# A change to a kernel

A Trainium2 kernel in raw Bass. Each change is traced through the code before it is run; then its result is given, and at the end why.

## The inputs

From the reference program:

~~~python
kernel_name = 'mk_flamingo_gated_d1_seqx_r8_2be15c'
~~~

The reference program's inputs, by name, type and shape:

~~~text
x: float32 [8, 128, 128]
ctx_1024: float32 [8, 128, 128]
g_xattn: float32 [1]
g_ffn: float32 [1]
L0_xattn_Wq: float32 [128, 128]
L0_xattn_bq: float32 [128]
L0_xattn_Wkv: float32 [128, 256]
L0_xattn_bkv: float32 [256]
L0_xattn_Wout: float32 [128, 128]
L0_xattn_bout: float32 [128]
L0_ffn_Wg: float32 [8, 128]
L0_ffn_W1: float32 [8, 512, 128]
L0_ffn_b1: float32 [8, 512]
L0_ffn_Wo: float32 [128, 256]
L0_ffn_bo: float32 [128]
~~~

## The kernel

This version passes the check below. Parts that the changes do not touch are left out, as marked.

~~~python
import concourse.bass as bass
from concourse import mybir
from contextlib import ExitStack
def flamingo_gated_block(nc, x, cT, pack1, wqkv, pack2, w1t, w1s, out):
    fp32, fp32r, u32 = mybir.dt.float32, mybir.dt.float32r, mybir.dt.uint32
    ALU, ACT, AX = mybir.AluOpType, mybir.ActivationFunctionType, mybir.AxisListType
    P, T, D = x.shape
    NH = 16
    HD = D // NH
    NG = 4
    HG = NH // NG
    GP = P // NG
# ... lines 13 to 15 left out
    LN_EPS, TOP_EPS = 1e-5, 1e-9
    T0 = 2
    RB = 4
    NP = T // 2
# ... lines 20 to 22 left out
    with es:
        def sb(name, shape, dt=fp32):
            return es.enter_context(nc.sbuf_tensor(name, shape, dt))
        def sem(name):
            return es.enter_context(nc.semaphore(name))
        xs = sb("xs", [P, T, D])
# ... lines 29 to 31 left out
        wproj = sb("wproj", [D, 3 * D])
        w1 = sb("w1", [D, NE, H2])
        w1l = sb("w1l", [D, NE, H2])
        ident = pk1[:, 0:128]
        head_mask = pk1[:, 128:132]
        row_mask = pk1[:, 132:136]
        bqc, bkc, bvc = pk1[:, 136:137], pk1[:, 137:138], pk1[:, 138:139]
        gates = pk1[:, 139:141]
        wout = pk2[:, 0:128]
        wo_in = pk2[:, 128:384]
        boutb = pk2[:, 384:512]
        bob = pk2[:, 512:640]
        wg_in = pk2[:, 640:648]
        wg_last = pk2[:, 648:656]
        iota8 = pk2[:, 656:664]
        ones_r = sb("ones_r", [P, P], fp32r)
        idle = sb("idle", [P, 512], mybir.dt.bfloat16)
        half_pow = sb("half_pow", [P, T])
        tanh_g = sb("tanh_g", [P, 2])
        wqs = sb("wqs", [D, D])
        bqs = sb("bqs", [D, 1])
        bvl = sb("bvl", [D, P])
        wout_t = sb("wout_t", [D, D])
        woT = sb("woT", [P, 2, D])
        wgT = sb("wgT", [D, NE])
        bob_t = sb("bob_t", [P, D])
        bout_t = sb("bout_t", [P, D])
        stats = sb("stats", [P, T, 6])
# ... lines 60 to 65 stand in the diff
        qk_lo = sb("qk_lo", [D, 2, 2, 2 * P], fp32r)
        q_hi_m = sb("q_hi_m", [D, 2, HG, P], fp32r)
# ... lines 68 to 77 left out
        x1 = sb("x1", [P, T, D])
        stats2 = sb("stats2", [P, 2, 6])
# ... lines 80 to 85 stand in the diff
        x_lo = sb("x_lo", [D, T, P], fp32r)
        lg = sb("lg", [P, T, NE])
# ... lines 88 to 103 left out
        w_hi = sb("w_hi", [D, NE, H2], fp32r)
# ... lines 105 to 113 left out
        ps = es.enter_context(nc.psum_tensor("ps", [P, 8, 512], fp32))
        MXB, SCB, PVB, QKB, AB, VEB = 0, 2, 4, 5, 6, 7
# ... lines 116 to 118 left out
        out_stored = [sem(f"out_stored{n}") for n in range(2)]
        pack1_loaded = sem("pack1_loaded")
# ... lines 121 to 127 stand in the diff
        pe_scores = sem("pe_scores")
        pe_values = sem("pe_values")
# ... lines 130 to 133 left out
        pe_xn2_turned = sem("pe_xn2_turned")
        pe_logits = sem("pe_logits")
        pe_hidden = sem("pe_hidden")
# ... lines 137 to 143 stand in the diff
        act_values = sem("act_values")
        act_attended = sem("act_attended")
        act_xn2 = sem("act_xn2")
        act_logits = sem("act_logits")
        act_router_exp = sem("act_router_exp")
        act_w1_high = sem("act_w1_high")
# ... lines 150 to 153 left out
        dve_v_zeroed = sem("dve_v_zeroed")
        dve_variances = sem("dve_variances")
# ... lines 156 to 162 stand in the diff
        dve_qk_low = sem("dve_qk_low")
        dve_maxima = sem("dve_maxima")
        dve_max_masked = sem("dve_max_masked")
# ... lines 166 to 172 stand in the diff
        dve_part_sums = sem("dve_part_sums")
        dve_gated_sums = sem("dve_gated_sums")
        dve_result = sem("dve_result")
        pool_constants = sem("pool_constants")
        pool_v_ones = sem("pool_v_ones")
# ... lines 178 to 184 stand in the diff
        pool_bias_residual = sem("pool_bias_residual")
        pool_residual = sem("pool_residual")
        block = es.enter_context(nc.Block())
        def bc(ap, n):
            return ap.unsqueeze(2).to_broadcast([ap.shape[0], ap.shape[1], n])
        def rep(ap, n):
# ... lines 191 to 196 stand in the diff
            flat = v_pad[:, :, :].rearrange("p b c -> p (b c)")
# ... lines 198 to 204 stand in the diff
        ROUTE = {EARLY: (2,), EARLY + 1: (3,), EARLY + 2: (4, 5), EARLY + 3: (6,), EARLY + 4: (7,), EARLY + 5: (8,),
                 EARLY + 6: (9, 10), EARLY + 7: (11,)}
        ROUTE_STAGES = 12
        steps = range(-3, T + 3)
        @block.sync
# ... lines 210 to 216 stand in the diff
                sp.dma_start(w1[:, 2 * n:2 * n + 2, :], w1t[:, 2 * n:2 * n + 2, :]).then_inc(w1_loaded[n], 16)
                sp.dma_start(w1l[:, 2 * n:2 * n + 2, :], w1s[:, 2 * n:2 * n + 2, :]).then_inc(w1_loaded[n], 16)
            for t in range(T):
                sp.wait_ge(dve_result, t + 1)
                sp.dma_start(out[t], y[:, t % 2, :]).then_inc(out_stored[t % 2], 16)
            for n in range(2):
                sp.wait_ge(out_stored[n], 16 * (T // 2))
        @block.gpsimd
        def _(pool):
            nc.gpsimd.memset(half_pow[:, :], -0.5).then_inc(pool_constants, 1)
            nc.gpsimd.memset(neg_max[:, :, :], 0.0).then_inc(pool_constants, 1)
            nc.gpsimd.memset(xn2[:, :, D - 1:D], 1.0).then_inc(pool_constants, 1)
            pool.wait_ge(pool_constants, 1)
            def inverse_deviation(n):
# ... lines 231 to 240 stand in the diff
                    pool.wait_ge(pack1_loaded, 16)
                pool.wait_ge(act_qk_high, 2 * p + 1)
                if t >= 2:
                    pool.wait_ge(pe_max_scores, 2 * (t - 1))
                nc.gpsimd.tensor_tensor(k_hi_m[:, t % 2], rep(qk_hi[:, p % 2, 1, c:c + P].bitcast(fp32), HG),
                                        bc(head_mask, P), ALU.mult).then_inc(pool_k_masked, 1)
            def queries_masked(t):
# ... lines 248 to 250 left out
                pool.wait_ge(act_qk_high, 2 * p + 2)
                nc.gpsimd.tensor_tensor(q_hi_m[:, t % 2], rep(qk_hi[:, p % 2, 0, c:c + P].bitcast(fp32), HG),
                                        bc(head_mask, P), ALU.mult).then_inc(pool_q_masked, 1)
                pool.wait_ge(dve_qk_low, 2 * p + 1)
                nc.gpsimd.tensor_tensor(q_lo_m[:, t % 2], rep(qk_lo[:, p % 2, 0, c:c + P].bitcast(fp32), HG),
                                        bc(head_mask, P), ALU.mult).then_inc(pool_q_masked, 1)
            def w1_centred(e):
                pool.wait_ge(w1_loaded[e // 2], 32)
                nc.gpsimd.tensor_tensor(w1[:, e, :], w1[:, e, :], w1l[:, e, :],
                                        ALU.subtract).then_inc(pool_w1_centred, 1)
            def w1_low(e):
                pool.wait_ge(act_w1_high, e + 1)
                nc.gpsimd.tensor_tensor(w_lo[:, e, :], w1[:, e, :], w_hi[:, e, :].bitcast(fp32),
                                        ALU.subtract).then_inc(pool_w1_low, 1)
            def expert_added(t, e):
# ... lines 266 to 268 left out
                nc.gpsimd.tensor_tensor(gacc[:, t % 2, :], gacc[:, t % 2, :], gl[:, e - 1, :],
                                        ALU.add).then_inc(pool_experts_added, 1)
# ... lines 271 to 276 stand in the diff
                                        ALU.mult).then_inc(pool_bias_residual, 1)
                pool.wait_ge(pool_bias_residual, 2 * b + 1)
                nc.gpsimd.tensor_tensor(x1[:, t:t + RB, :], x1[:, t:t + RB, :], bo_share[:, :, :],
                                        ALU.add).then_inc(pool_bias_residual, 1)
# ... lines 281 to 302 stand in the diff
                        expert_added(0, e)
            for t in range(T):
                if t == RB:
                    bias_residual(1)
                for e in range(4 if t == 0 else 1, NE - 2 if t < T - 1 else LAST_ADDED + 1):
# ... lines 308 to 313 stand in the diff
                act.wait_ge(pe_scores, 2 * t + half + 1)
                if t >= 2:
                    act.wait_ge(pe_values, 2 * (t - 2) + half + 1)
                nc.scalar.activation(probs[:, t % 2, 2 * half:2 * half + 2, :], ps[:, SCB:SCB + 2, :],
                                     ACT.Exp).then_inc(act_probs, 1)
            def logits_out(t):
                act.wait_ge(pe_logits, t + 1)
                nc.scalar.copy(lg[:, t, :], ps[:, AB, 0:NE]).then_inc(act_logits, 1)
            def router_exp(b):
                act.wait_ge(dve_routed, ROUTE_STAGES * b + 2)
# ... lines 324 to 338 stand in the diff
                    act.wait_ge(dve_v_zeroed, 1)
                if p >= 2:
                    act.wait_ge(pe_values, 4 * (p - 1))
                nc.scalar.copy(v_heads(4 * (p % 2), 4)[:, :, :, 0:HD],
                               ps[:, AB, 0:2 * P].rearrange("p (b k c) -> p b k c", b=4,
                                                            c=HD)).then_inc(act_v, 1)
            def sigmoid(n):
                if n >= 3:
                    act.wait_ge(dve_gated, 2 * (n - 2))
                for k, e in enumerate(((0, 2),) if n < LAST else ((0, 1), (1, 2))):
                    act.wait_ge(pe_hidden, n + 1 + k)
                    b = 2 * (n % 3)
                    nc.scalar.activation(sig[:, n % 3, e[0]:e[1], :], ps[:, b + e[0]:b + e[1], HH:H2],
                                         ACT.Sigmoid).then_inc(act_sigmoids, 1)
            def hidden_out(t):
# ... lines 354 to 356 left out
                nc.scalar.copy(gT[:, t % 2, :, :], ps[:, 6, 0:2 * P]).then_inc(act_gated, 1)
# ... lines 358 to 397 stand in the diff
                    if t >= 2:
                        act.wait_ge(pe_attention_out, t - 1)
                    nc.scalar.copy(attT[:, t % 2, :], ps[:, AB, 0:P]).then_inc(act_attended, 1)
                if on(i - 2):
                    t = i - 2
# ... lines 403 to 409 stand in the diff
                    sigmoid(0)
                if i == T:
                    sigmoid(3)
                if i == T + 1:
                    sigmoid(5)
                if i == T + 2:
                    sigmoid(6)
            for n in range(EARLY, T * PAIRS):
                sigmoid(n)
# ... lines 419 to 424 left out
        def _(dve):
# ... lines 426 to 430 left out
            def statistics(n):
                tiles = range(GROUPS[n], GROUPS[n + 1])
                dve.wait_ge(x_loaded[n > 0], 16)
                for t in tiles:
                    last = nc.vector.bn_stats(stats[:, t, :], xs[:, t, :])
                link(last)
                for t in tiles:
                    last = nc.vector.bn_aggr(mv[:, t, :], stats[:, t, :])
                link(last)
# ... lines 440 to 449 stand in the diff
                dve.wait_ge(act_qk_high, 2 * (p + 1))
# ... lines 451 to 457 stand in the diff
                dve.wait_ge(pe_max_scores, 2 * t + half + 1)
                if half == 0 and t >= 2:
                    dve.wait_ge(pe_maxima_turned, t - 1)
                if half == 0 and t == 0:
                    dve.wait_ge(pool_constants, 3)
                nm = neg_max[:, t % 2, :].rearrange("p (g c) -> p g c", g=NG)
                nc.vector.tensor_reduce(nm[:, 2 * half:2 * half + 2, 0:HG],
                                        ps[:, MXB:MXB + 2, :].rearrange("p g (r j) -> p g r j", r=HG),
                                        AX.X, ALU.max, negate=True).then_inc(dve_maxima, 1)
            def route(b, stages):
                t0 = RB * b
                L = lg[:, t0:t0 + RB, :]
                for k in stages:
                    if k > 0:
                        dve.wait_ge(dve_routed, ROUTE_STAGES * b + k)
                    if k == 0:
                        dve.wait_ge(act_logits, t0 + RB)
                        last = nc.vector.tensor_reduce(lmax[:, :], L, AX.X, ALU.max)
                    elif k == 1:
                        last = nc.vector.tensor_tensor(lsub[:, :, :], L, bc(lmax[:, :], NE), ALU.subtract)
                    elif k == 2:
                        dve.wait_ge(act_router_exp, b + 1)
                        if b:
                            link(nc.vector.tensor_scalar(lsub[:, :, :], pe8[:, :, :], -1.0, 1.0, ALU.mult, ALU.add))
                            link(nc.vector.reciprocal(lsub[:, :, :], lsub[:, :, :]))
                            link(nc.vector.tensor_tensor(pe8[:, :, :], pe8[:, :, :], lsub[:, :, :], ALU.mult))
                        last = nc.vector.tensor_reduce(psum8[:, :], pe8[:, :, :], AX.X, ALU.add)
                    elif k == 3:
                        last = nc.vector.reciprocal(prec8[:, :], psum8[:, :])
                    elif k == 4:
                        last = nc.vector.tensor_tensor(pr8[:, :, :], pe8[:, :, :], bc(prec8[:, :], NE), ALU.mult)
                    elif k == 5:
                        for n in range(RB):
                            last = nc.vector.max(top8[:, n, :], pr8[:, n, :])
                    elif k == 6:
                        for n in range(RB):
                            nc.vector.max_index(idx8[:, n, :], top8[:, n, :], pr8[:, n, :])
                        last = nc.vector.tensor_tensor(s2[:, :], top8[:, :, 0], top8[:, :, 1], ALU.add)
                    elif k == 7:
                        nc.vector.tensor_copy(idxf[:, :, :], idx8[:, :, 0:2])
                        last = nc.vector.tensor_scalar(s2[:, :], s2[:, :], TOP_EPS, None, ALU.add)
                    elif k == 8:
                        for n in range(2):
                            nc.vector.tensor_tensor(eq8[:, n, :, :], rep(iota8, RB), bc(idxf[:, :, n], NE),
                                                    ALU.is_equal)
                        last = nc.vector.reciprocal(r2[:, :], s2[:, :])
                    elif k == 9:
                        last = nc.vector.tensor_tensor(w2[:, :, :], top8[:, :, 0:2], bc(r2[:, :], 2), ALU.mult)
                    elif k == 10:
                        nc.vector.tensor_tensor(scomb[:, t0:t0 + RB], w2[:, :, 0], w2[:, :, 1], ALU.add)
                        for n in range(2):
                            last = nc.vector.tensor_tensor(eq8[:, n, :, :], eq8[:, n, :, :], bc(w2[:, :, n], NE),
                                                           ALU.mult)
                    else:
                        last = nc.vector.tensor_tensor(comb[:, t0:t0 + RB, :], eq8[:, 0, :, :], eq8[:, 1, :, :],
                                                       ALU.add)
                    last.then_inc(dve_routed, 1)
            def gated(n):
# ... lines 516 to 518 left out
                for e in (2 * (n % PAIRS), 2 * (n % PAIRS) + 1):
# ... lines 520 to 531 left out
                    nc.vector.scalar_tensor_tensor(dst, ps[:, 2 * (n % 3) + e % 2, 0:HH], comb[:, t, e:e + 1],
                                                   sig[:, n % 3, e % 2, :], ALU.mult,
                                                   ALU.mult).then_inc(dve_gated, 1)
                    if n == LAST and e == NE - 2:
                        dve.wait_ge(pool_experts_added, (NE - 3) * t + LAST_ADDED)
                        dve.wait_ge(dve_part_sums, T)
                        nc.vector.tensor_tensor(gb[:, :], gb[:, :], gacc[:, t % 2, :],
                                                ALU.add).then_inc(dve_part_sums, 1)
                if n == LAST - 1 or (n < LAST and n % PAIRS == PAIRS - 1):
                    dve.wait_ge(dve_gated, 2 * (n + 1))
                    nc.vector.tensor_tensor(gb[:, :], gl[:, e - 2, :], gl[:, e - 1, :],
                                            ALU.add).then_inc(dve_part_sums, 1)
            def experts_sum(t):
                if t >= 2:
                    dve.wait_ge(pe_gated_turned, t - 1)
                if t < T - 1:
                    dve.wait_ge(dve_part_sums, t + 1)
                    dve.wait_ge(pool_experts_added, (NE - 3) * (t + 1))
                    nc.vector.tensor_tensor(gsum[:, t % 2, :], gb[:, :], gacc[:, t % 2, :],
                                            ALU.add).then_inc(dve_gated_sums, 1)
                else:
                    dve.wait_ge(dve_part_sums, T + 1)
                    link(nc.vector.tensor_tensor(gb[:, :], gb[:, :], gl[:, NE - 3, :], ALU.add))
                    dve.wait_ge(dve_gated, NE * T)
                    nc.vector.tensor_tensor(gsum[:, t % 2, :], gb[:, :], gl[:, NE - 2, :],
                                            ALU.add).then_inc(dve_gated_sums, 1)
            def result(t):
# ... lines 559 to 563 left out
                nc.vector.tensor_tensor(y[:, t % 2, :], ps[:, 7, 0:D], x1[:, t, :], ALU.add).then_inc(dve_result, 1)
# ... lines 565 to 594 stand in the diff
                    if t == 0:
                        dve.wait_ge(pool_residual, 1)
                    nc.vector.tensor_tensor(x1[:, t, :], ps[:, VEB, 0:D], x1[:, t, :], ALU.add).then_inc(dve_x1, 1)
                    dve.wait_ge(dve_x1, t + 1)
                    link(nc.vector.bn_stats(stats2[:, t % 2, :], x1[:, t, :]))
# ... lines 600 to 607 stand in the diff
                    route(0, range(2, 8))
                if i == 0:
# ... lines 610 to 615 stand in the diff
                    o = ps[:, VEB, 0:2 * P].rearrange("p (k c) -> p k c", c=GP)[:, :, 0:2 * (HD + 1)].rearrange(
# ... lines 617 to 621 left out
                    nc.vector.tensor_tensor(att[:, t % 2, :].rearrange("p (k h c) -> p k h c", h=2, c=HD),
                                            o[:, :, :, 0:HD],
                                            rd.unsqueeze(3).to_broadcast([P, NH // 2, 2, HD]),
                                            ALU.mult).then_inc(dve_attended, 1)
                if on(i + 1):
# ... lines 627 to 630 left out
                    nc.vector.tensor_tensor(max_m[:, t % 2, :, :], rep(ps[:, VEB, 0:P], HG), bc(row_mask, P),
# ... lines 632 to 640 stand in the diff
                if i == T:
# ... lines 642 to 661 stand in the diff
                    gated(0)
# ... lines 663 to 671 left out
            for n in range(EARLY, T * PAIRS):
# ... lines 673 to 679 left out
                elif n % PAIRS == PAIRS - 1 and EARLY < n < LAST:
# ... lines 681 to 684 left out
        @block.tensor
# ... lines 686 to 705 stand in the diff
                last.then_inc(pe_v_projected, 1)
            def max_scores(t, half):
                n = 2 * t + half
                p, c = t // 2, P * (t % 2)
                if half == 0:
                    pe.wait_ge(act_qk_high, 2 * (p + 1))
                    pe.wait_ge(pool_k_masked, t + 1)
                if n >= 1:
                    pe.wait_ge(dve_maxima, n)
                for g in (2 * half, 2 * half + 1):
                    r = slice(GP * g, GP * (g + 1))
                    last = mm(ps[:, MXB + g % 2, :], qk_hi[r, p % 2, 0, c:c + P], k_hi_m[r, t % 2, :, :], start=True,
                              stop=True)
                last.then_inc(pe_max_scores, 1)
            def scores(t, half):
# ... lines 721 to 724 left out
                if half == 0:
                    pe.wait_ge(pool_q_masked, 2 * (t + 1))
                    pe.wait_ge(dve_qk_low, 2 * (p + 1))
                    if t == 0:
                        pe.wait_ge(dve_ones, 1)
                gs = [(ps[:, SCB + g % 2, :], slice(GP * g, GP * (g + 1))) for g in (2 * half, 2 * half + 1)]
                for o, r in gs:
                    mm(o, qk_hi[r, p % 2, 1, c:c + P], q_hi_m[r, t % 2, :, :], start=True, stop=False)
                for o, r in gs:
                    mm(o, qk_hi[r, p % 2, 1, c:c + P], q_lo_m[r, t % 2, :, :], start=False, stop=False)
                for o, r in gs:
                    mm(o, qk_lo[r, p % 2, 1, c:c + P], q_hi_m[r, t % 2, :, :], start=False, stop=False)
                if half == 0:
                    pe.wait_ge(dve_max_masked, t + 1)
                for o, r in gs:
                    last = mm(o, ones_r[r, :], max_m[r, t % 2, :, :], start=False, stop=True)
                last.then_inc(pe_scores, 1)
            def weighted(t, half):
                pe.wait_ge(act_probs, 2 * t + half + 1)
                if half == 0:
                    pe.wait_ge(act_v, t // 2 + 1)
# ... lines 746 to 749 left out
                for gp in range(2):
                    for r in range(HG):
                        last = mm(ps[GP * r:GP * (r + 1), PVB, P * gp:P * (gp + 1)], v_slot(t, half, HG * gp + r),
                                  probs[:, t % 2, 2 * half + gp, P * r:P * (r + 1)], start=(half == 0 and gp == 0),
# ... lines 754 to 762 stand in the diff
                if j == 0:
                    pe.wait_ge(dve_x_low, t + 1)
# ... lines 765 to 774 left out
                for e in (2 * j, 2 * j + 1):
                    o = ps[:, 2 * (n % 3) + e % 2, :]
                    mm(o, x_hi[:, t, :], w_hi[:, e, :], start=True, stop=False)
                    mm(o, x_hi[:, t, :], w_lo[:, e, :], start=False, stop=False)
                    last = mm(o, x_lo[:, t, :], w_hi[:, e, :], start=False, stop=True)
                    if n == LAST and e % 2 == 0:
                        last.then_inc(pe_hidden, 1)
# ... lines 782 to 787 stand in the diff
                    last = mm(ps[:, 7, 0:D], gT[:, t % 2, k, :], woT[:, k, :], start=(k == 0), stop=(k == 1))
                last.then_inc(pe_ffn_out, 1)
            def turn(t):
                pe.wait_ge(dve_gated_sums, t + 1)
                if t == 0:
                    pe.wait_ge(act_logits, T)
                else:
                    pe.wait_ge(act_gated, t)
# ... lines 796 to 817 stand in the diff
                    if on(i):
                        pe.wait_ge(dve_max_masked, i + 1)
                    mm(ps[:, VEB, 0:D], attT[:, t % 2, :], wout_t[:, :], start=True,
                       stop=True).then_inc(pe_attention_out, 1)
                if on(i - 1):
# ... lines 823 to 842 stand in the diff
                    t = i - 1
# ... lines 844 to 848 left out
                    for k in range(2):
                        last = nc.tensor.transpose(ps[:, VEB, P * k:P * (k + 1)],
                                                   o_sb[:, t % 2, P * k:P * (k + 1)], ident)
                    last.then_inc(pe_values_turned, 1)
                if on(i):
                    weighted(i, 0)
                if on(i + 1):
                    t = i + 1
                    pe.wait_ge(dve_maxima, 2 * (t + 1))
                    if t == 1:
                        pe.wait_ge(dve_bout_scaled, 1)
# ... lines 860 to 879 stand in the diff
                if i == T:
                    experts(3)
                if on(i - 2):
                    t = i - 2
                    if on(i - 1):
# ... lines 885 to 891 stand in the diff
                if i == T + 1:
# ... lines 893 to 903 left out
def kernel(**inputs):
# ... lines 905 to 909 left out
    T, P, D = x.shape
# ... lines 911 to 933 left out
    w1t = W1.transpose(2, 0, 1).copy()
    w1t[127] = b1
    w1s = np.broadcast_to(W1[:, :, 127][None], (D, NE, H2)).copy()
# ... lines 937 to 953 left out
~~~

## The check

Each version is built for the chip and then run in the instruction-level simulator with its race detector on. The run must end, and the outputs must be finite and agree with the reference within bounds. A version can fail by a data race, a semaphore race, a deadlock, NaN or inf, wrong values, a read of memory that it has not written, or a refusal by the build. The simulator fills memory that was never written with NaN and refuses most reads of bytes that still belong to an earlier tile. The race detector takes semaphore waits and drains, with what follows from them, as order. Queue order serves between TensorE's matmuls and transposes, except in the row-tile case below; on another engine it does not order a compute instruction's write after an earlier compute instruction's read, whatever the distance. It also counts as data races, when nothing orders them, two engines on one PSUM bank and 32-partition quadrant, reads included; two matmuls from different row tiles of one tiling mode into one bank and quadrant; and two Pool instructions in which different Q7 cores both read or both write the same 16 partitions, the cores being counted from each operand's start partition. A wait on an engine's compute instruction covers its earlier compute instructions. Most reads of SBUF or PSUM bytes last written under another tensor's name are refused, padding included.

## Change 1, to the kernel above

~~~diff
--- before.py
+++ after.py
@@ -60,6 +60,7 @@
         mv = sb("mv", [P, T, 2])
         var_eps = sb("var_eps", [P, T])
         rstd = sb("rstd", [P, T])
+        shift = sb("shift", [P, T])
         xn = sb("xn", [P, 4, D])
         xT = sb("xT", [D, 2, 2 * P])
         qk_hi = sb("qk_hi", [D, 2, 2, 2 * P], fp32r)
@@ -80,6 +81,7 @@
         mv2 = sb("mv2", [P, 2, 2])
         var2 = sb("var2", [P, 2])
         rstd2 = sb("rstd2", [P, 2])
+        shift2 = sb("shift2", [P, 2])
         xn2 = sb("xn2", [P, 2, D])
         xn2T = sb("xn2T", [D, 2, P])
         x_hi = sb("x_hi", [D, T, P], fp32r)
@@ -121,7 +123,8 @@
         pack2_loaded = sem("pack2_loaded")
         wqkv_loaded = sem("wqkv_loaded")
         pe_xn_turned = sem("pe_xn_turned")
-        pe_projected = sem("pe_projected")
+        pe_keys = sem("pe_keys")
+        pe_queries = sem("pe_queries")
         pe_v_projected = sem("pe_v_projected")
         pe_max_scores = sem("pe_max_scores")
         pe_maxima_turned = sem("pe_maxima_turned")
@@ -137,7 +140,11 @@
         pe_gated_turned = sem("pe_gated_turned")
         pe_ffn_out = sem("pe_ffn_out")
         act_tanh = sem("act_tanh")
+        act_xn = sem("act_xn")
         act_xT = sem("act_xT")
+        act_normed2 = sem("act_normed2")
+        act_out_weights = sem("act_out_weights")
+        act_ffn_weights = sem("act_ffn_weights")
         act_qk_high = sem("act_qk_high")
         act_v = sem("act_v")
         act_probs = sem("act_probs")
@@ -156,7 +163,7 @@
         dve_wq_scaled = sem("dve_wq_scaled")
         dve_bq_scaled = sem("dve_bq_scaled")
         dve_ones = sem("dve_ones")
-        dve_out_weights = sem("dve_out_weights")
+        dve_v_bias = sem("dve_v_bias")
         dve_bout_scaled = sem("dve_bout_scaled")
         dve_ffn_weights = sem("dve_ffn_weights")
         dve_xn = sem("dve_xn")
@@ -166,7 +173,6 @@
         dve_attended = sem("dve_attended")
         dve_x1 = sem("dve_x1")
         dve_variance2 = sem("dve_variance2")
-        dve_xn2 = sem("dve_xn2")
         dve_x_low = sem("dve_x_low")
         dve_routed = sem("dve_routed")
         dve_gated = sem("dve_gated")
@@ -178,7 +184,9 @@
         pool_rstd = sem("pool_rstd")
         pool_k_masked = sem("pool_k_masked")
         pool_q_masked = sem("pool_q_masked")
+        pool_shift = sem("pool_shift")
         pool_rstd2 = sem("pool_rstd2")
+        pool_shift2 = sem("pool_shift2")
         pool_w1_centred = sem("pool_w1_centred")
         pool_w1_low = sem("pool_w1_low")
         pool_experts_added = sem("pool_experts_added")
@@ -191,6 +199,10 @@
             return ap.unsqueeze(1).to_broadcast([ap.shape[0], n, ap.shape[1]])
         def on(t):
             return 0 <= t < T
+        def queries_bank(p):
+            return SCB + 1 if p == 0 else QKB
+        def xn_bank(p):
+            return PVB if p == 0 else QKB
         def v_heads(b, n):
             return v_pad[:, b:b + n, 0:256].rearrange("p b (k c) -> p b k c", c=GP)
         def v_slot(t, half, k):
@@ -198,7 +210,8 @@
             at = (t % 4) * 2 * VB + 256 * half + GP * k
             return flat[:, at:at + GP]
         GROUPS = (0, T0, 2 * T0, T)
-        FILL = (16, 4, 8, 4)
+        FILL = (12, 4, 8, 6)
+        REST = 3
         LAST = T * PAIRS - 1
         LAST_ADDED = 3
         EARLY = 7
@@ -210,7 +223,6 @@
         def _(sp):
             sp.dma_start(xs[:, 0:T0], x[:, 0:T0]).then_inc(x_loaded[0], 16)
             sp.dma_start(pk1[:, :], pack1).then_inc(pack1_loaded, 16)
-            sp.dma_start(wproj[:, :], wqkv).then_inc(wqkv_loaded, 16)
             sp.dma_start(xs[:, T0:T], x[:, T0:T]).then_inc(x_loaded[1], 16)
             sp.dma_start(pk2[:, :], pack2).then_inc(pack2_loaded, 16)
             for n in range(PAIRS):
@@ -231,10 +243,13 @@
                 g = slice(GROUPS[n], GROUPS[n + 1])
                 pool.wait_ge(dve_variances, n + 1)
                 nc.gpsimd.tensor_tensor(rstd[:, g], var_eps[:, g], half_pow[:, g], ALU.pow).then_inc(pool_rstd, 1)
+                if n:
+                    pool.wait_ge(pool_rstd, n + 1)
+                    nc.gpsimd.scalar_tensor_tensor(shift[:, g], mv[:, g, 0], -1.0, rstd[:, g], ALU.mult,
+                                                   ALU.mult).then_inc(pool_shift, 1)
             inverse_deviation(0)
             pool.wait_ge(dve_v_zeroed, 1)
             nc.gpsimd.memset(v_heads(0, 8)[:, :, :, HD:HD + 1], 1.0).then_inc(pool_v_ones, 1)
-            inverse_deviation(1)
             def keys_masked(t):
                 p, c = t // 2, P * (t % 2)
                 if t == 0:
@@ -271,6 +286,8 @@
             def bias_residual(b):
                 t = RB * b
                 pool.wait_ge(dve_routed, ROUTE_STAGES * (b + 1))
+                if b == 0:
+                    pool.wait_ge(act_ffn_weights, 2)
                 if b:
                     pool.wait_ge(pool_bias_residual, 2 * b)
                 nc.gpsimd.tensor_tensor(bo_share[:, :, :], rep(bob_t[:, :], RB), bc(scomb[:, t:t + RB], D),
@@ -281,22 +298,29 @@
             for i in steps:
                 if on(i + 1):
                     queries_masked(i + 1)
-                if i == 0:
-                    pool.wait_ge(dve_bout_scaled, 1)
-                    nc.gpsimd.tensor_tensor(x1[:, :, :], xs[:, :, :], rep(bout_t[:, :], T),
-                                            ALU.add).then_inc(pool_residual, 1)
+                if on(i):
+                    w1_centred(i)
+                if on(i + 2):
+                    keys_masked(i + 2)
+                if i == -2:
+                    inverse_deviation(1)
+                if i == -1:
+                    inverse_deviation(2)
                 if on(i - 2):
                     t = i - 2
                     pool.wait_ge(dve_variance2, t + 1)
                     nc.gpsimd.tensor_tensor(rstd2[:, t % 2:t % 2 + 1], var2[:, t % 2:t % 2 + 1],
                                             half_pow[:, 0:1], ALU.pow).then_inc(pool_rstd2, 1)
-                if on(i + 2):
-                    keys_masked(i + 2)
-                if i == -2:
-                    inverse_deviation(2)
+                    pool.wait_ge(pool_rstd2, t + 1)
+                    nc.gpsimd.scalar_tensor_tensor(shift2[:, t % 2:t % 2 + 1], mv2[:, t % 2, 0:1], -1.0,
+                                                   rstd2[:, t % 2:t % 2 + 1], ALU.mult,
+                                                   ALU.mult).then_inc(pool_shift2, 1)
                 if on(i):
-                    w1_centred(i)
                     w1_low(i)
+                if i == 0:
+                    pool.wait_ge(dve_bout_scaled, 1)
+                    nc.gpsimd.tensor_tensor(x1[:, :, :], xs[:, :, :], rep(bout_t[:, :], T),
+                                            ALU.add).then_inc(pool_residual, 1)
                 if i == T:
                     bias_residual(0)
                     for e in range(1, 4):
@@ -308,6 +332,7 @@
                     expert_added(t, e)
         @block.scalar
         def _(act):
+            act.dma_start(wproj[:, :], wqkv).then_inc(wqkv_loaded, 16)
             act.dma_start(cts[:, 0:T0], cT[:, 0:T0]).then_inc(ctx_loaded[0], 16)
             act.dma_start(cts[:, T0:T], cT[:, T0:T]).then_inc(ctx_loaded[1], 16)
             def exp(t, half):
@@ -324,15 +349,27 @@
                 nc.scalar.activation(pe8[:, :, :], lsub[:, :, :],
                                      ACT.Sigmoid if b else ACT.Exp).then_inc(act_router_exp, 1)
             def high_parts(p):
-                act.wait_ge(pe_projected, p + 1)
                 if p == 0:
+                    act.wait_ge(pe_keys, 1)
                     act.wait_ge(pack1_loaded, 16)
-                    act.wait_ge(dve_bq_scaled, 1)
+                else:
+                    act.wait_ge(pe_queries, p + 1)
                 if p >= 2:
                     act.wait_ge(pe_scores, 4 * (p - 1))
-                for k in (1, 0):
-                    nc.scalar.activation(qk_hi[:, p % 2, k, :], ps[:, QKB, 2 * k * P:2 * (k + 1) * P], ACT.Identity,
-                                         bias=(bqs[:, :], bkc)[k]).then_inc(act_qk_high, 1)
+                nc.scalar.activation(qk_hi[:, p % 2, 1, :], ps[:, QKB, 2 * P:4 * P], ACT.Identity,
+                                     bias=bkc).then_inc(act_qk_high, 1)
+                if p == 0:
+                    act.wait_ge(pe_queries, 1)
+                    act.wait_ge(dve_bq_scaled, 1)
+                nc.scalar.activation(qk_hi[:, p % 2, 0, :], ps[:, queries_bank(p), 0:2 * P], ACT.Identity,
+                                     bias=bqs[:, :]).then_inc(act_qk_high, 1)
+            def normalized(t):
+                if t in GROUPS:
+                    act.wait_ge(pool_shift, GROUPS.index(t))
+                if t >= 4:
+                    act.wait_ge(pe_xn_turned, t // 2 - 1)
+                nc.scalar.activation(xn[:, t % 4, :], xs[:, t, :], ACT.Identity, bias=shift[:, t:t + 1],
+                                     scale=rstd[:, t:t + 1]).then_inc(act_xn, 1)
             def values_in(p):
                 act.wait_ge(pe_v_projected, p + 1)
                 if p == 0:
@@ -358,40 +395,62 @@
             for i in steps:
                 if on(i):
                     exp(i, 0)
+                if i % 2 == 0 and on(i + 2):
+                    high_parts((i + 2) // 2)
+                    values_in((i + 2) // 2)
+                if i % 2 == 1 and on(i + 3):
+                    p = (i + 3) // 2
+                    act.wait_ge(pe_xn_turned, p + 1)
+                    if p >= 2:
+                        act.wait_ge(pe_queries, p - 1)
+                    nc.scalar.copy(xT[:, p % 2, :], ps[:, xn_bank(p), 0:2 * P]).then_inc(act_xT, 1)
                 if on(i - 1):
                     t = i - 1
                     act.wait_ge(pe_values, 2 * (t + 1))
                     if t >= 2:
                         act.wait_ge(pe_values_turned, t - 1)
                     nc.scalar.copy(o_sb[:, t % 2, :], ps[:, PVB, 0:2 * P]).then_inc(act_values, 1)
+                if i == T:
+                    sigmoid(1)
                 if on(i - 3):
                     logits_out(i - 3)
-                if i == T:
-                    sigmoid(1)
-                if i % 2 == 0 and on(i + 2):
-                    high_parts((i + 2) // 2)
-                    values_in((i + 2) // 2)
                 if i == -2:
+                    normalized(2)
+                    normalized(3)
                     nc.scalar.activation(tanh_g[:, :], gates, ACT.Tanh).then_inc(act_tanh, 1)
+                if i == -1:
+                    act.wait_ge(pack2_loaded, 16)
+                    act.wait_ge(act_tanh, 1)
+                    nc.scalar.activation(wout_t[:, :], wout, ACT.Copy,
+                                         scale=tanh_g[:, 0:1]).then_inc(act_out_weights, 1)
+                    nc.scalar.activation(woT[:, :, :].rearrange("p k d -> p (k d)"), wo_in, ACT.Copy,
+                                         scale=tanh_g[:, 1:2]).then_inc(act_ffn_weights, 1)
+                    nc.scalar.activation(bob_t[:, :], bob, ACT.Copy,
+                                         scale=tanh_g[:, 1:2]).then_inc(act_ffn_weights, 1)
+                if i >= 0 and on(i + 4):
+                    normalized(i + 4)
                 if on(i):
+                    act.wait_ge(pool_w1_centred, i + 1)
+                    nc.scalar.copy(w_hi[:, i, :], w1[:, i, :]).then_inc(act_w1_high, 1)
                     exp(i, 1)
                 if i == T - 2:
                     router_exp(0)
                 if i == T - 1:
                     nc.scalar.activation(table[:, :], tanh_g[:, 0:1], ACT.Sigmoid)
-                if on(i):
-                    act.wait_ge(pool_w1_centred, i + 1)
-                    nc.scalar.copy(w_hi[:, i, :], w1[:, i, :]).then_inc(act_w1_high, 1)
                 if i == T:
                     sigmoid(2)
                 if i == T + 1:
                     sigmoid(4)
-                if i % 2 == 1 and on(i + 3):
-                    p = (i + 3) // 2
-                    act.wait_ge(pe_xn_turned, p + 1)
-                    if p >= 2:
-                        act.wait_ge(pe_projected, p - 1)
-                    nc.scalar.copy(xT[:, p % 2, :], ps[:, QKB, 0:2 * P]).then_inc(act_xT, 1)
+                if on(i - 2):
+                    t = i - 2
+                    act.wait_ge(pool_shift2, t + 1)
+                    if t == 0:
+                        act.wait_ge(pool_constants, 3)
+                    if t >= 2:
+                        act.wait_ge(pe_xn2_turned, t - 1)
+                    nc.scalar.activation(xn2[:, t % 2, 0:D - 1], x1[:, t, 0:D - 1], ACT.Identity,
+                                         bias=shift2[:, t % 2:t % 2 + 1],
+                                         scale=rstd2[:, t % 2:t % 2 + 1]).then_inc(act_normed2, 1)
                 if on(i - 1):
                     t = i - 1
                     act.wait_ge(pe_attended_turned, t + 1)
@@ -403,7 +462,6 @@
                     act.wait_ge(pe_xn2_turned, t + 1)
                     if t >= 2:
                         act.wait_ge(pe_logits, t - 1)
-                        act.wait_ge(dve_x_low, t - 1)
                     nc.scalar.copy(xn2T[:, t % 2, :], ps[:, AB, 0:P]).then_inc(act_xn2, 1)
                     nc.scalar.copy(x_hi[:, t, :], ps[:, AB, 0:P]).then_inc(act_xn2, 1)
                 if i == T - 1:
@@ -440,10 +498,8 @@
                 nc.vector.tensor_scalar(var_eps[:, tiles[0]:tiles[-1] + 1], mv[:, tiles[0]:tiles[-1] + 1, 1],
                                         LN_EPS, None, ALU.add).then_inc(dve_variances, 1)
             def normalized(t):
-                if t in GROUPS:
-                    dve.wait_ge(pool_rstd, 1 + GROUPS.index(t))
-                if t >= 4:
-                    dve.wait_ge(pe_xn_turned, t // 2 - 1)
+                if t == 0:
+                    dve.wait_ge(pool_rstd, 1)
                 nc.vector.tensor_scalar(xn[:, t % 4, :], xs[:, t, :], mv[:, t, 0:1], rstd[:, t:t + 1],
                                         ALU.subtract, ALU.mult).then_inc(dve_xn, 1)
             def low_parts(p):
@@ -451,7 +507,8 @@
                 if p >= 2:
                     dve.wait_ge(pe_scores, 4 * (p - 1))
                 for k in range(2):
-                    nc.vector.scalar_tensor_tensor(qk_lo[:, p % 2, k, :], ps[:, QKB, 2 * k * P:2 * (k + 1) * P],
+                    nc.vector.scalar_tensor_tensor(qk_lo[:, p % 2, k, :],
+                                                   ps[:, (queries_bank(p), QKB)[k], 2 * k * P:2 * (k + 1) * P],
                                                    (bqs[:, :], bkc)[k], qk_hi[:, p % 2, k, :].bitcast(fp32),
                                                    ALU.add, ALU.subtract).then_inc(dve_qk_low, 1)
             def maxima(t, half):
@@ -565,30 +622,25 @@
             nc.vector.memset(idle[:, :], 0.0).then_inc(dve_idle_zeroed, 1)
             nc.vector.memset(v_pad[:, :, :], 0.0).then_inc(dve_v_zeroed, 1)
             statistics(0)
+            normalized(0)
+            normalized(1)
             dve.wait_ge(wqkv_loaded, 16)
             nc.vector.tensor_scalar(wqs[:, :], wproj[:, 0:D], SCALE, None, ALU.mult).then_inc(dve_wq_scaled, 1)
-            normalized(0)
-            normalized(1)
             dve.wait_ge(pack1_loaded, 16)
             nc.vector.tensor_scalar(bqs[:, :], bqc, SCALE, None, ALU.mult).then_inc(dve_bq_scaled, 1)
+            statistics(1)
             nc.vector.tensor_scalar(ones_r[:, :], ident, 0.0, 1.0, ALU.mult, ALU.add).then_inc(dve_ones, 1)
+            dve.wait_ge(dve_ones, 1)
+            nc.vector.tensor_scalar(bvl[:, :], ones_r[:, :].bitcast(fp32), bvc, None, ALU.mult).then_inc(dve_v_bias, 1)
             dve.wait_ge(dve_bq_scaled, 1)
             for i in steps:
+                if on(i - 3):
+                    t = i - 3
+                    dve.wait_ge(act_xn2, 2 * (t + 1))
+                    nc.vector.tensor_tensor(x_lo[:, t, :], ps[:, AB, 0:P], x_hi[:, t, :].bitcast(fp32),
+                                            ALU.subtract).then_inc(dve_x_low, 1)
                 if on(i + 1):
                     maxima(i + 1, 0)
-                if i == 0:
-                    dve.wait_ge(pack2_loaded, 16)
-                    dve.wait_ge(act_tanh, 1)
-                    nc.vector.tensor_scalar(wout_t[:, :], wout, tanh_g[:, 0:1], None,
-                                            ALU.mult).then_inc(dve_out_weights, 1)
-                    nc.vector.tensor_scalar(bvl[:, :], ones_r[:, :].bitcast(fp32), bvc, None,
-                                            ALU.mult).then_inc(dve_out_weights, 1)
-                if i == 1:
-                    nc.vector.tensor_scalar(woT[:, :, :].rearrange("p k d -> p (k d)"), wo_in, tanh_g[:, 1:2], None,
-                                            ALU.mult).then_inc(dve_ffn_weights, 1)
-                    nc.vector.tensor_scalar(bob_t[:, :], bob, tanh_g[:, 1:2], None,
-                                            ALU.mult).then_inc(dve_ffn_weights, 1)
-                    nc.vector.tensor_tensor(wgT[:, :], wg_in, wg_last, ALU.subtract).then_inc(dve_ffn_weights, 1)
                 if on(i - 2):
                     t = i - 2
                     dve.wait_ge(pe_attention_out, t + 1)
@@ -600,8 +652,6 @@
                     link(nc.vector.bn_aggr(mv2[:, t % 2, :], stats2[:, t % 2, :]))
                     nc.vector.tensor_scalar(var2[:, t % 2:t % 2 + 1], mv2[:, t % 2, 1:2], LN_EPS, None,
                                             ALU.add).then_inc(dve_variance2, 1)
-                if i == -2:
-                    statistics(1)
                 if on(i + 1):
                     maxima(i + 1, 1)
                 if i == T - 1:
@@ -610,6 +660,7 @@
                     dve.wait_ge(pe_value_bias, 1)
                     nc.vector.scalar_tensor_tensor(bout_t[:, :], boutb, tanh_g[:, 0:1], ps[:, VEB, 0:D], ALU.mult,
                                                    ALU.add).then_inc(dve_bout_scaled, 1)
+                    nc.vector.tensor_tensor(wgT[:, :], wg_in, wg_last, ALU.subtract).then_inc(dve_ffn_weights, 1)
                 if on(i - 1):
                     t = i - 1
                     dve.wait_ge(pe_values_turned, t + 1)
@@ -632,9 +683,7 @@
                                             ALU.mult).then_inc(dve_max_masked, 1)
                 if i % 2 == 0 and on(i + 2):
                     low_parts((i + 2) // 2)
-                if i == -2:
-                    normalized(2)
-                    normalized(3)
+                if i == -1:
                     statistics(2)
                 if i == T - 1:
                     route(0, range(8, ROUTE_STAGES))
@@ -642,20 +691,6 @@
                     gated(1)
                 if i == T + 1:
                     gated(4)
-                if on(i - 2):
-                    t = i - 2
-                    dve.wait_ge(pool_rstd2, t + 1)
-                    if t >= 2:
-                        dve.wait_ge(pe_xn2_turned, t - 1)
-                    nc.vector.tensor_scalar(xn2[:, t % 2, 0:D - 1], x1[:, t, 0:D - 1], mv2[:, t % 2, 0:1],
-                                            rstd2[:, t % 2:t % 2 + 1], ALU.subtract, ALU.mult).then_inc(dve_xn2, 1)
-                if on(i + 4) and i >= 0:
-                    normalized(i + 4)
-                if on(i - 3):
-                    t = i - 3
-                    dve.wait_ge(act_xn2, 2 * (t + 1))
-                    nc.vector.tensor_tensor(x_lo[:, t, :], xn2T[:, t % 2, :], x_hi[:, t, :].bitcast(fp32),
-                                            ALU.subtract).then_inc(dve_x_low, 1)
                 if i == T - 2:
                     route(0, range(0, 2))
                 if i == T - 1:
@@ -686,20 +721,23 @@
         def _(pe):
             mm = nc.tensor.matmul
             def project(p):
-                pe.wait_ge(act_xT, p + 1)
                 if p < 2:
                     pe.wait_ge(ctx_loaded[p], 16)
+                if p >= 1:
+                    pe.wait_ge(act_xT, p + 1)
                 c0 = cts[:, 2 * p:2 * p + 2, :].rearrange("d t p -> d (t p)")
-                mm(ps[:, QKB, 2 * P:4 * P], wproj[:, D:2 * D], c0, start=True, stop=True)
+                mm(ps[:, QKB, 2 * P:4 * P], wproj[:, D:2 * D], c0, start=True, stop=True).then_inc(pe_keys, 1)
                 if p == 0:
                     pe.wait_ge(dve_wq_scaled, 1)
-                mm(ps[:, QKB, 0:2 * P], wqs[:, :], xT[:, p % 2, :], start=True, stop=True).then_inc(pe_projected, 1)
-                if p >= 3:
-                    pe.wait_ge(act_logits, 2 * p - 4)
+                    pe.wait_ge(act_xT, p + 1)
+                mm(ps[:, queries_bank(p), 0:2 * P], wqs[:, :], xT[:, p % 2, :], start=True,
+                   stop=True).then_inc(pe_queries, 1)
+                if p == 1:
+                    pe.wait_ge(act_v, 1)
                 elif p == 2:
                     pe.wait_ge(act_attended, 1)
-                elif p == 1:
-                    pe.wait_ge(act_v, 1)
+                elif p >= 3:
+                    pe.wait_ge(dve_x_low, 2 * p - 4)
                 for n in range(2):
                     last = mm(ps[:, AB, n * P:(n + 1) * P], cts[:, 2 * p + n, :], wproj[:, 2 * D:3 * D], start=True,
                               stop=True)
@@ -754,9 +792,10 @@
                                   stop=(half == 1 and gp == 1))
                 last.then_inc(pe_values, 1)
             def logits(t):
-                pe.wait_ge(act_xn2, 2 * (t + 1))
+                pe.wait_ge(dve_x_low, t + 1)
+                pe.wait_ge(act_v, min((t + 3) // 2 + 2, NP))
                 if t == 0:
-                    pe.wait_ge(dve_ffn_weights, 3)
+                    pe.wait_ge(dve_ffn_weights, 1)
                 mm(ps[:, AB, 0:NE], xn2T[:, t % 2, :], wgT[:, :], start=True, stop=True).then_inc(pe_logits, 1)
             def experts(n):
                 t, j = n // PAIRS, n % PAIRS
@@ -782,6 +821,8 @@
                 last.then_inc(pe_hidden, 1)
             def down(t):
                 pe.wait_ge(act_gated, t + 1)
+                if t == 0:
+                    pe.wait_ge(act_ffn_weights, 2)
                 if t >= 1:
                     pe.wait_ge(dve_result, t)
                 for k in range(2):
@@ -796,22 +837,35 @@
                 for k in range(2):
                     last = nc.tensor.transpose(ps[:, 6, P * k:P * (k + 1)], gsum[:, t % 2, P * k:P * (k + 1)], ident)
                 last.then_inc(pe_gated_turned, 1)
-            def keep_busy(n):
+            def keep_busy(n, bank):
                 for _ in range(n):
-                    mm(ps[:, VEB, :], idle[:, 0:P], idle[:, :], start=True, stop=True)
+                    mm(ps[:, bank, :], idle[:, 0:P], idle[:, :], start=True, stop=True)
             pe.wait_ge(dve_idle_zeroed, 1)
-            keep_busy(FILL[0])
+            keep_busy(FILL[0], VEB)
             pe.wait_ge(pack1_loaded, 16)
             pe.wait_ge(wqkv_loaded, 16)
             for i in steps:
                 if on(i + 1):
                     max_scores(i + 1, 0)
                 if i == -1:
-                    keep_busy(FILL[2])
+                    keep_busy(FILL[2], VEB)
                 if i == T:
                     experts(1)
                 if on(i):
                     scores(i, 0)
+                if i % 2 == 0 and on(i + 2):
+                    project((i + 2) // 2)
+                if i % 2 == 1 and on(i + 3):
+                    p = (i + 3) // 2
+                    if p == 0:
+                        pe.wait_ge(dve_xn, 2)
+                    else:
+                        pe.wait_ge(act_xn, 2 * p)
+                        pe.wait_ge(dve_qk_low, 2 * p)
+                    for n in range(2):
+                        last = nc.tensor.transpose(ps[:, xn_bank(p), n * P:(n + 1) * P], xn[:, (2 * p + n) % 4, :],
+                                                   ident)
+                    last.then_inc(pe_xn_turned, 1)
                 if on(i - 2):
                     t = i - 2
                     pe.wait_ge(act_attended, t + 1)
@@ -823,20 +877,19 @@
                     weighted(i - 1, 1)
                 if on(i - 3):
                     logits(i - 3)
-                if on(i + 1):
-                    max_scores(i + 1, 1)
-                if i == -1:
-                    keep_busy(FILL[3])
                 if i == T:
                     experts(2)
                 if i == T + 1:
                     experts(4)
-                if i % 2 == 0 and on(i + 2):
-                    project((i + 2) // 2)
+                if on(i + 1):
+                    max_scores(i + 1, 1)
+                if i == -1:
+                    keep_busy(FILL[3], VEB)
                 if on(i):
                     scores(i, 1)
                 if i == 0:
-                    pe.wait_ge(dve_out_weights, 2)
+                    pe.wait_ge(act_out_weights, 1)
+                    pe.wait_ge(dve_v_bias, 1)
                     pe.wait_ge(dve_max_masked, 1)
                     mm(ps[:, VEB, 0:D], bvl[:, :], wout_t[:, :], start=True, stop=True).then_inc(pe_value_bias, 1)
                 if on(i - 1):
@@ -860,20 +913,10 @@
                     elif t >= 2:
                         pe.wait_ge(dve_attended, t - 1)
                     nc.tensor.transpose(ps[:, VEB, 0:P], neg_max[:, t % 2, :], ident).then_inc(pe_maxima_turned, 1)
-                if i % 2 == 1 and on(i + 3):
-                    p = (i + 3) // 2
-                    pe.wait_ge(dve_xn, 2 * p + 2)
-                    if p >= 1:
-                        pe.wait_ge(dve_qk_low, 2 * p)
-                    for n in range(2):
-                        last = nc.tensor.transpose(ps[:, QKB, n * P:(n + 1) * P], xn[:, (2 * p + n) % 4, :], ident)
-                    last.then_inc(pe_xn_turned, 1)
-                    if p == 0:
-                        keep_busy(FILL[1])
                 if on(i - 1):
                     t = i - 1
                     pe.wait_ge(dve_attended, t + 1)
-                    pe.wait_ge(act_v, min(i // 2 + 2, NP) if i >= 0 else 1)
+                    pe.wait_ge(act_v, min(i // 2 + 2, NP))
                     if t >= 2:
                         pe.wait_ge(act_logits, t - 1)
                     nc.tensor.transpose(ps[:, AB, 0:P], att[:, t % 2, :], ident).then_inc(pe_attended_turned, 1)
@@ -885,7 +928,9 @@
                         pe.wait_ge(act_attended, i)
                     else:
                         pe.wait_ge(act_logits, t)
-                    pe.wait_ge(dve_xn2, t + 1)
+                    if on(i):
+                        keep_busy(REST, AB)
+                    pe.wait_ge(act_normed2, t + 1)
                     nc.tensor.transpose(ps[:, AB, 0:P], xn2[:, t % 2, :], ident).then_inc(pe_xn2_turned, 1)
                 if i == T - 1:
                     experts(0)
~~~

### Trace

1. The hunks, in diff order.
- New SBUF `shift` [P,T] and `shift2` [P,2].
- `pe_projected` becomes `pe_keys` and `pe_queries`. Added: `act_xn`, `act_normed2`, `act_out_weights`, `act_ffn_weights`, `dve_v_bias`, `pool_shift`, `pool_shift2`. Gone: `dve_out_weights`, `dve_xn2`.
- `queries_bank(0)` is bank 3, otherwise 5; `xn_bank(0)` is bank 4, otherwise 5. FILL changes and REST = 3 is new.
- The `wproj` load moves from the sync queue to the Act queue.
- Pool: computes `shift` and `shift2`, reorders its steps, and moves the residual later.
- Act: split `high_parts`, tiles 2..7 of `xn`, the tanh-scaled weights, `xn2`, and a new step order.
- DVE: loses those jobs; `x_lo` now reads bank AB (6) at the start of a step; `bvl`, `statistics(1)` and `wgT` move.
- PE: `project` and the `xn` transposes move earlier in the step, REST fillers go into AB, and waits are renamed.

2. Preamble and p = 0. DVE runs `statistics(0)`, then `normalized(0)` under `dve.wait_ge(pool_rstd, 1)`, which Pool's `inverse_deviation(0)` meets. PE at i=-3 waits `dve_xn` 2 and transposes into bank 4. Act at i=-3 waits `pe_xn_turned` 1 and copies `xT`.
At i=-2 `project(0)` writes keys to bank 5, waits `act_xT` 1, and writes queries to bank 3. Could Act read bank 5 while PE writes it? The query matmul is in bank 3, so no. `scores(0,0)` later rewrites bank 3, behind `pe.wait_ge(dve_qk_low, 2 * (p + 1))`, which covers DVE's read, itself behind `act_qk_high`. Closed.

3. Shift for tiles 2 and 3. Pool at i=-2 runs `keys_masked(0)` (needs `act_qk_high` 1), then `inverse_deviation(1)`, needing `dve_variances` 2 from DVE's preamble. It waits for its own `pool_rstd` before reading `rstd`. Act at i=-2 has finished `high_parts(0)` before `normalized(2)` waits `pool_shift` 1. No cycle there. After i=-2 `act_xn` is 2.

4. p = 1. PE at i=-1 waits `act_xn` 2 and `dve_qk_low` 2, both reached at i=-2. Act at i=-1 then passes `pe_xn_turned` 2 and copies from bank 5. `project(1)` waits `act_xT` 2 before its key matmul touches bank 5. Closed for p = 1.

5. Act at i=0: `exp(0,0)`, `high_parts(1)`, `values_in(1)`, and later
`if i >= 0 and on(i + 4): normalized(i + 4)`,
which is tile 4. Its waits are `pool_shift` 2 (Pool's `inverse_deviation(2)` at i=-1, fed by DVE's `statistics(2)` at i=-1) and `pe_xn_turned` 1. Both are met, and `act_xn` becomes 3. Then `w_hi` of expert 0 waits `pool_w1_centred` 1, which Pool issues before it waits for `act_w1_high`. Closed.

6. p = 2 at i=1. Question: is tile 5 normalized before something waits for its transpose? Act's order inside step 1 is `exp(1,0)`, then
`if i % 2 == 1 and on(i + 3):` with `p = (i + 3) // 2` = 2 and `act.wait_ge(pe_xn_turned, p + 1)`, a wait for 3.
`normalized(i + 4)`, tile 5, stands further down the same step.
PE's third increment of `pe_xn_turned` is on its p = 2 transposes, also at i=1, behind `pe.wait_ge(act_xn, 2 * p)`, a wait for 4.
Increments of `act_xn` come only from Act's `normalized`: tiles 2 and 3 at i=-2, none at i=-1 (the condition asks `i >= 0`), tile 4 at i=0, tile 5 at i=1. When Act reaches the wait the count is 3.

7. Can anything break that circle? `dve_xn` counts only tiles 0 and 1 and is a different semaphore. The wait for 4 is not a slip: the transposes read `xn[:, (2 * p + n) % 4, :]`, tiles 4 and 5. The Act loop from `exp(i, 0)` to `normalized` is printed unbroken, so no unseen increment lies between. Act's instruction stream has one program counter, so the wait blocks the later activation.
In the version before, DVE normalized tile 5 and Act copied `xT` late in its step, so PE's wait was fed by another engine. Here Act waits for PE, PE waits for Act, and the awaited activation is behind Act's own wait. The cycle holds on every schedule.

8. Remaining places, AB first. `x_lo(t)` reads AB after `act_xn2`; the next AB writes are `project(3)` behind `dve_x_low` 2 and `logits(t)` behind `dve_x_low` t+1 and `act_v`. The REST fillers follow `pe.wait_ge(act_attended, i)`, and `logits` of the same step (from i=3) has already waited for the DVE read. No bank conflict appears.

9. Moved weights. `bout_t` reads `tanh_g` and `pk2` without its old waits on `act_tanh` and `pack2_loaded`. It follows `dve.wait_ge(pe_value_bias, 1)`; PE had waited `act_out_weights` 1, and Act had waited both before that. `woT` is covered by `act_ffn_weights` 2 in `down`, and `bob_t` by the same wait in `bias_residual`.

10. `shift2`, `rstd2` and `mv2` slots are reused after two tiles. DVE's x1 step for tile t waits `pe_attention_out` t+1, and PE by then has passed `act_normed2` t. The earlier readers are done. `xn2` is guarded by `pe_xn2_turned` t-1, its last column by `pool_constants` 3.

11. Legality. `scalar_tensor_tensor` on Pool reads and writes SBUF only, so the PSUM ban is not touched; whether the builder takes that opcode on Pool, the Trainium skill does not say. The `[P,1]` scale and bias of ACTIVATE are stated to be legal by the Trainium skill's "ScalarE: Activation LUTs".

12. Weighing. Only the circle of step 6 is a fault, and it is certain: at i=1 Act waits `pe_xn_turned` 3 with `act_xn` at 3, while PE waits `act_xn` 4. No race was found on the path up to it. The forecast is a deadlock in step i=1, with no output stored.

Verdict before the run: it deadlocks (chance of passing: 2 in 100).

### Result

The version was refused by the build.

~~~text
ValueError: I-98: Engine Pool is invalid for TensorScalarPtr instruction. Must be DVE. A scalar_tensor_tensor runs only on the Vector engine (DVE), and the compiler refuses the program. Use nc.vector.scalar_tensor_tensor
  line 996, in kernel: flamingo_gated_block(nc, *args, out)
  line 236, in flamingo_gated_block: @block.gpsimd
  line 306, in _: inverse_deviation(1)
  line 248, in inverse_deviation: nc.gpsimd.scalar_tensor_tensor(shift[:, g], mv[:, g, 0], -1.0, rstd[:, g], ALU.mult,
~~~

## Trying a fix

The build stops at `inverse_deviation(1)`, at the first `nc.gpsimd.scalar_tensor_tensor`: that opcode is a TensorScalarPtr instruction and runs only on DVE. Step 11 raised the question and left it open. Change 1 added this call for `shift` and a second one for `shift2`, so both must go. The repair has to supply -mean * rstd on Pool, which already builds `tensor_tensor`. Multiplying the mean by a tile of -1.0 before the power, and by the power's result after the existing wait, leaves every count alone. A move to DVE would add waits there. The refusal hid the circle of step 6: at i=1 Act waits `pe_xn_turned` 3 with `act_xn` at 3, while PE waits for 4. Tile 5 has to be normalized before Act's wait; starting `normalized` one step earlier supplies it.

~~~diff
--- before.py
+++ after.py
@@ -62,4 +62,5 @@
         rstd = sb("rstd", [P, T])
         shift = sb("shift", [P, T])
+        minus_one = sb("minus_one", [P, T])
         xn = sb("xn", [P, 4, D])
         xT = sb("xT", [D, 2, 2 * P])
@@ -236,4 +237,5 @@
         @block.gpsimd
         def _(pool):
+            nc.gpsimd.memset(minus_one[:, :], -1.0)
             nc.gpsimd.memset(half_pow[:, :], -0.5).then_inc(pool_constants, 1)
             nc.gpsimd.memset(neg_max[:, :, :], 0.0).then_inc(pool_constants, 1)
@@ -243,9 +245,10 @@
                 g = slice(GROUPS[n], GROUPS[n + 1])
                 pool.wait_ge(dve_variances, n + 1)
+                if n:
+                    nc.gpsimd.tensor_tensor(shift[:, g], mv[:, g, 0], minus_one[:, g], ALU.mult)
                 nc.gpsimd.tensor_tensor(rstd[:, g], var_eps[:, g], half_pow[:, g], ALU.pow).then_inc(pool_rstd, 1)
                 if n:
                     pool.wait_ge(pool_rstd, n + 1)
-                    nc.gpsimd.scalar_tensor_tensor(shift[:, g], mv[:, g, 0], -1.0, rstd[:, g], ALU.mult,
-                                                   ALU.mult).then_inc(pool_shift, 1)
+                    nc.gpsimd.tensor_tensor(shift[:, g], shift[:, g], rstd[:, g], ALU.mult).then_inc(pool_shift, 1)
             inverse_deviation(0)
             pool.wait_ge(dve_v_zeroed, 1)
@@ -310,10 +313,11 @@
                     t = i - 2
                     pool.wait_ge(dve_variance2, t + 1)
+                    nc.gpsimd.tensor_tensor(shift2[:, t % 2:t % 2 + 1], mv2[:, t % 2, 0:1], minus_one[:, 0:1],
+                                            ALU.mult)
                     nc.gpsimd.tensor_tensor(rstd2[:, t % 2:t % 2 + 1], var2[:, t % 2:t % 2 + 1],
                                             half_pow[:, 0:1], ALU.pow).then_inc(pool_rstd2, 1)
                     pool.wait_ge(pool_rstd2, t + 1)
-                    nc.gpsimd.scalar_tensor_tensor(shift2[:, t % 2:t % 2 + 1], mv2[:, t % 2, 0:1], -1.0,
-                                                   rstd2[:, t % 2:t % 2 + 1], ALU.mult,
-                                                   ALU.mult).then_inc(pool_shift2, 1)
+                    nc.gpsimd.tensor_tensor(shift2[:, t % 2:t % 2 + 1], shift2[:, t % 2:t % 2 + 1],
+                                            rstd2[:, t % 2:t % 2 + 1], ALU.mult).then_inc(pool_shift2, 1)
                 if on(i):
                     w1_low(i)
@@ -428,6 +432,6 @@
                     nc.scalar.activation(bob_t[:, :], bob, ACT.Copy,
                                          scale=tanh_g[:, 1:2]).then_inc(act_ffn_weights, 1)
-                if i >= 0 and on(i + 4):
-                    normalized(i + 4)
+                if i >= -1 and on(i + 5):
+                    normalized(i + 5)
                 if on(i):
                     act.wait_ge(pool_w1_centred, i + 1)
~~~

Only `tensor_tensor` and `memset` remain in the patched Pool lines, and the waits on `pool_rstd` and `pool_rstd2` cover the products issued before the powers. Tiles 4 to 7 are now normalized at i=-1 to 2, so `act_xn` is 4 before i=1 and 6 before i=3. Tile 4 waits for `statistics(2)` and `inverse_deviation(2)` of i=-1, neither of which needs Act's later work. The new tile is small. The remaining risk is an order fault that the refusal hid, perhaps at a left-out line. Chance of passing: 77 in 100.

The patched version passed the check.

The run confirms that the build takes the patched Pool lines and that the check ends with no deadlock or race; the patched version was not run on a chip. The patch cures both faults and keeps the change's division of work. It costs one more Pool instruction per shift and a small tile. Placing the `normalized` call above the `xT` copy in the same step would also break the circle. No run tested either half alone.

## Why change 1 failed

The rule that decides the case comes from the message: a `scalar_tensor_tensor` runs only on the Vector engine, whatever its operands and shapes. In the printed code before the change, every such call was on `nc.vector`; the Pool calls for `shift` and `shift2` came with the change. By the second rule, an engine must not wait for another whose own wait needs an instruction further down the first engine's stream. Before the change, DVE fed PE's wait, so Act's wait closed no circle.

On a chip. The build refuses this version, so no program exists and nothing reaches a chip.

The trace in hindsight. Step 11 went wrong. It met "`scalar_tensor_tensor` on Pool", checked only that the operands lie in SBUF, and left open whether that engine takes the opcode. Step 12 then treated the question as closed ("Only the circle of step 6 is a fault"), although a build refusal comes before any wait is executed. Its forecast of a deadlock therefore named the wrong failure. In the printed code of the version before, every `scalar_tensor_tensor` is on `nc.vector`, while the printed Pool computations are `tensor_tensor` and `memset`. That is a warning, not proof; the rule itself comes from the message.

The circle of steps 6 and 7 stands by the code, but no run showed it: the build stopped first, and the patched version no longer has it. There `if i >= -1 and on(i + 5):` normalizes tile 4 at i=-1 and tile 5 at i=0, so `act_xn` can reach 4 before the wait at i=1.

To carry over. When a change puts a new instruction on Pool, settle first whether that engine accepts the opcode, apart from where its operands lie: a `scalar_tensor_tensor` is refused there by the build, before any wait counts.
